# A change to a kernel

A Trainium2 kernel in raw Bass. Each change is traced through the code before it is run; then its result is given, and at the end why.

## The inputs

From the reference program:

~~~python
kernel_name = 'mk_xattn_ffn_d4_seqx_r8_612d60'
~~~

The reference program's inputs, by name, type and shape:

~~~text
x: float32 [8, 128, 128]
ctx_1024: float32 [8, 128, 128]
L0_xattn_wq_w: float32 [128, 128]
L0_xattn_wq_b: float32 [128]
L0_xattn_wk_w: float32 [128, 128]
L0_xattn_wk_b: float32 [128]
L0_xattn_wv_w: float32 [128, 128]
L0_xattn_wv_b: float32 [128]
L0_xattn_wo_w: float32 [128, 128]
L0_xattn_wo_b: float32 [128]
L0_ffn_Wg: float32 [128, 8]
L0_ffn_gamma: float32 [8, 128]
L0_ffn_beta: float32 [8, 128]
L0_ffn_W1: float32 [8, 128, 512]
L0_ffn_b1: float32 [8, 512]
L0_ffn_W2: float32 [8, 512, 128]
L0_ffn_b2: float32 [8, 128]
L1_xattn_Wk: float32 [128, 128]
L1_xattn_bk: float32 [128]
L1_xattn_Wv: float32 [128, 128]
L1_xattn_bv: float32 [128]
L1_xattn_Wq: float32 [16, 128, 128]
L1_xattn_bq: float32 [16, 128]
L1_xattn_Wo: float32 [2048, 128]
L1_xattn_bo: float32 [128]
L1_xattn_Wg: float32 [128, 512]
L1_xattn_bg: float32 [512]
L1_xattn_Wl: float32 [128, 512]
L1_xattn_bl: float32 [512]
L1_xattn_Wm: float32 [512, 128]
L1_xattn_bm: float32 [128]
L1_xattn_g1: float32 [128]
L1_xattn_b1: float32 [128]
L1_xattn_g2: float32 [128]
L1_xattn_b2: float32 [128]
L1_ffn_Wg: float32 [128, 16]
L1_ffn_bg: float32 [16]
L1_ffn_bias: float32 [16]
L1_ffn_W1: float32 [16, 128, 256]
L1_ffn_b1: float32 [16, 256]
L1_ffn_W2: float32 [16, 256, 128]
L1_ffn_b2: float32 [16, 128]
L2_xattn_Wq: float32 [128, 128]
L2_xattn_bq: float32 [128]
L2_xattn_Wk: float32 [128, 128]
L2_xattn_bk: float32 [128]
L2_xattn_Wv: float32 [128, 128]
L2_xattn_bv: float32 [128]
L2_xattn_Wo: float32 [128, 128]
L2_xattn_bo: float32 [128]
L2_ffn_router_w: float32 [8, 128]
L2_ffn_w_gate: float32 [8, 128, 512]
L2_ffn_w_up: float32 [8, 128, 512]
L2_ffn_w_down: float32 [8, 512, 128]
L3_xattn_w_sim: float32 [384]
L3_xattn_b_sim: float32 [1]
L3_xattn_W_qv: float32 [512, 128]
L3_xattn_b_qv: float32 [128]
L3_ffn_router_w: float32 [8, 128]
L3_ffn_router_b: float32 [8]
L3_ffn_w1: float32 [8, 128, 512]
L3_ffn_b1: float32 [8, 512]
L3_ffn_w2: float32 [8, 512, 128]
L3_ffn_b2: float32 [8, 128]
L3_ffn_gamma: float32 [128]
L3_ffn_beta: float32 [128]
~~~

## The kernel

This version passes the check below. Parts that the changes do not touch are left out, as marked.

~~~python
import concourse.bass as bass
from concourse import mybir
from contextlib import ExitStack
NB, P, D = 8, 128, 128
T = NB * P
H = 16
DH = D // H
E0, F0 = 8, 512
E1, F1 = 16, 256
E2, F2 = 8, 512
F3 = 512
FM = 512
# ... lines 13 to 31 left out
    for step in range(groups):
        for stage, positions, lag in order:
# ... lines 34 to 37 left out
def pipelined(eng, order, groups, iterations, close):
    for stage, n, back in stages(order, groups, True, False):
        stage(0, n)
    close()
    if iterations > 1:
        with eng.Fori(1, iterations) as it:
            for stage, n, back in stages(order, groups, True, True):
                stage(it - back, n)
            close()
    for stage, n, back in stages(order, groups, False, True):
        stage(iterations - 1, n)
    close()
class Steps:
    def __init__(self, eng, sem):
        self.eng, self.sem, self.n = eng, sem, 0
    def one(self):
        self.n += 1
        return 1
# ... lines 56 to 60 left out
def build(nc, x_in, ctx_in, ctxT_in, cols_in, rows_in, sq_in, w0_in, w1q_in, w1o_in, w1m_in, w1_in,
# ... lines 62 to 69 left out
    with ctx:
# ... lines 71 to 76 left out
        xnT = sb("xn_feat", [D, T])
        ctxT = sb("ctx_feat", [D, T])
        kT = sb("keys_feat", [D, T])
        qT = sb("queries_feat", [D, T])
        iv = sb("values_ctx", [P, NB, D])
        mv = sb("values_state", [P, NB, D])
        xm = iv
        ctx_tok = mv
        att = sb("att_tok", [P, NB, D])
# ... lines 86 to 109 left out
        hT = hT_all
        normed = scratch[:, 4:8, :].rearrange("p (s a) t -> p s (a t)", s=2)
        w_in = sb("weights_in", [P, 1024])
        w_hi = sb("weights_in_hi", [P, 2, 1024], F32R)
        w_lo = sb("weights_in_lo", [P, 2, 1024], F32R)
# ... lines 115 to 121 left out
        in_hi = sb("input_hi", [D, 2, T], F32R)
        in_lo = sb("input_lo", [D, 2, T], F32R)
# ... lines 124 to 198 left out
        def row(name):
            at, n = ROWS[name]
            return rows[:, at:at + n]
        def row_b(name):
            return row(name)[:, None, :].broadcast_to([P, NB, D])
        def w(name, i=0, n=None):
            at, size = SQS[name]
            return sq[:, at + i:at + i + (n or size)]
        banks = [ctx.enter_context(nc.psum_tensor(f"banks{i}", [P, 2, 512], F32)) for i in range(4)]
        bank = [banks[i // 2][:, i % 2, :] for i in range(8)]
# ... lines 209 to 231 left out
        norm_tok_ready = sem("norm_tok_ready")
        transposed = sem("transposed")
        feat_ready = sem("feat_ready")
# ... lines 235 to 283 left out
        input_ready = sem("input_ready")
# ... lines 285 to 288 left out
        w_in_ready = [sem("w_in_ready0"), sem("w_in_ready1")]
# ... lines 290 to 293 left out
        projected_act = sem("projected_act")
# ... lines 295 to 326 left out
        rows_wanted = sem("rows_wanted")
# ... lines 328 to 355 left out
        class FFN:
# ... lines 357 to 359 left out
            def w1(self, part, sub, fc):
                return part[:, sub, fc * P:(fc + 1) * P]
            def up(self, part, sub, fc):
# ... lines 363 to 370 left out
            def hidden_bank(self, n, k):
                return k % 3 if self.gated else (self.FC * n + k) % 4
# ... lines 373 to 379 stand in the diff
        class Experts(FFN):
# ... lines 381 to 387 stand in the diff
                self.sums_turned_at = (7, 1) if gated else (5, 1)
                self.cw_rows, self.turn_at, self.gamma = cw_rows, turn_at, gamma
                self.steps, self.plain = 2 * experts, plain
                self.new_from = self.plain // 2
                self.ring = 8 // self.FC
                self.lag = self.ring // 2
# ... lines 394 to 411 left out
            def hidden_bank(self, step, fc):
                k = step * self.FC + fc
                return k % 2 if self.gated else k % 4
# ... lines 415 to 421 stand in the diff
                k = step * self.FC + fc
                return self.at["hidden"] + (2 * k + (2 if up else 1) if self.gated else k + 1)
            def first_count(self, step, fc):
                return self.at["first"] + step * self.FC + fc + 1
            def gated_count(self, step, fc):
                return self.at["gated"] + step * self.FC + fc + 1
            def scaled_count(self, step, fc):
                return self.at["scaled"] + (step - self.plain) * self.FC + fc + 1
# ... lines 430 to 450 left out
        cw_rows1 = nc.dram_tensor("cw_rows1", [E1, T], F32).ap()
        cw_rows2 = nc.dram_tensor("cw_rows2", [E2, T], F32).ap()
        ffn0 = Experts(E0, F0, False, ACT.Relu, "b1_0", None, cw_rows0, 4, 2, "gamma0")
        ffn1 = Experts(E1, F1, False, ACT.Relu, "b1_1", ffn0, cw_rows1, 6, 3)
# ... lines 455 to 469 left out
        def _(sp):
# ... lines 471 to 482 left out
            def load_weights(source, f, sub):
# ... lines 484 to 486 left out
                sp.dma_start(w_in[:, 0:cut], source[:, 0:cut]).then_inc(w_in_loaded, 16)
                sp.wait_ge(w_out_free[sub], 1)
                sp.sem_inc(w_out_free[sub], -1)
                sp.dma_start(w_out[:, sub, 0:end - cut], source[:, cut:end]).then_inc(w_out_loaded[sub], 16)
            def load_mixed(source, f, meanwhile=None):
                cut, end = f.in_columns(), f.columns()
                def load_first(e):
                    sp.wait_ge(w_loaded_free, 1)
                    sp.sem_inc(w_loaded_free, -1)
                    sp.dma_start(w_in[:, 0:cut], source[e, :, 0:cut]).then_inc(w_in_loaded, 16)
                def load_second(e):
                    if e < 2:
                        sp.wait_ge(w_out_free[e], 1)
                        sp.sem_inc(w_out_free[e], -1)
                    elif e < f.new_from + 2:
                        sp.wait_ge(outputs_done, f.outputs_count(f.last_step(e - 2)))
                    else:
                        sp.wait_ge(w2_split, f.split_count(e - 2))
                    sp.dma_start(w_out[:, e % 2, 0:end - cut], source[e, :, cut:end])\
                        .then_inc(w_out_loaded[e % 2], 16)
# ... lines 507 to 514 left out
                for e in range(2):
                    load_first(e)
                    load_second(e)
                if meanwhile:
                    meanwhile()
# ... lines 520 to 527 stand in the diff
                sp.sem_inc(cw_stored, -16)
                load_wide(f.new_from)
# ... lines 530 to 537 stand in the diff
                    load_second(e)
                    if e >= f.new_from + 2:
# ... lines 540 to 561 left out
        def _(pool):
# ... lines 563 to 593 left out
            def inverse_roots(halves=(0, 1)):
                for half in halves:
                    four = slice(4 * half, 4 * half + 4)
                    pool.wait_ge(var_ready, 1)
                    pool.sem_inc(var_ready, -1)
                    pool.tensor_tensor(rstd[:, four], var_eps[:, four], neg_half[:, four], ALU.pow)\
                        .then_inc(rstd_ready, 1)
# ... lines 601 to 612 left out
            def low_first(e):
# ... lines 614 to 617 left out
                pool.sem_inc(w_in_ready[e], 1)
                pool.sem_inc(w_loaded_free, 1)
            def narrow_attention(prune):
                def spread_queries_keys(it, n):
# ... lines 622 to 634 left out
                    pool.tensor_copy(q_b_hi[:, at, :], qT[:, tok]).then_inc(st.sem, st.one())
# ... lines 636 to 678 left out
                def low_gates(it, n):
# ... lines 680 to 683 left out
                    pool.sem_inc(w_in_ready[0], 1)
# ... lines 685 to 706 left out
            def low_weights(lo, raw, hi, gamma):
                if gamma is not None:
                    pool.tensor_scalar(raw, raw, gamma, None, ALU.mult).then_inc(st.sem, st.one())
                    pool.wait_ge(st.sem, st.n)
                return pool.tensor_tensor(lo, raw, hi, ALU.subtract)
            def split_weights(f, sub, gamma=None):
                n = slice(0, f.in_columns())
                pool.wait_ge(w_in_loaded, 16)
                pool.sem_inc(w_in_loaded, -16)
                pool.wait_ge(w_in_free[sub], 1)
                pool.sem_inc(w_in_free[sub], -1)
                pool.tensor_scalar(w_hi[:, sub, n], w_in[:, n], 1.0 if gamma is None else gamma, None, ALU.mult)\
                    .then_inc(st.sem, st.one())
                pool.wait_ge(st.sem, st.n)
                low_weights(w_lo[:, sub, n], w_in[:, n], w_hi[:, sub, n], gamma).then_inc(st.sem, st.one())
                pool.wait_ge(st.sem, st.n)
                pool.sem_inc(w_in_ready[sub], 1)
                pool.sem_inc(w_loaded_free, 1)
                st.close()
            def mixed(f):
                def split_first(e):
                    n = slice(0, f.in_columns())
                    pool.wait_ge(w1_rounded, f.round_count(e))
                    low_weights(w_lo[:, e % 2, n], w_in[:, n], w_hi[:, e % 2, n],
                                col(f.gamma, e) if f.gamma else None).then_inc(st.sem, st.one())
                    pool.wait_ge(st.sem, st.n)
                    pool.sem_inc(w_in_ready[e % 2], 1)
# ... lines 734 to 748 left out
                def scale(s, fc):
                    (e, half), h = f.order[s], h_full[:, f.slot(s, fc), :]
                    pool.wait_ge(cw_wide_loaded[e % 2], f.wide_count(e))
# ... lines 752 to 759 stand in the diff
                    split_first(4)
                split_second(f.new_from)
                for s in range(f.plain, f.steps):
# ... lines 763 to 775 left out
            def mlp_rows():
                pool.wait_ge(rows_wanted, 1)
                pool.sem_inc(rows_wanted, -1)
                pool.tensor_tensor(mv[:, :, :], xm[:, :, :], row_b("bm1"), ALU.add).then_inc(rows_added, 1)
# ... lines 780 to 784 left out
            def wide_attention():
# ... lines 786 to 805 left out
                def mlp_weights(it, n):
# ... lines 807 to 819 left out
                    if n == 18:
                        pool.wait_ge(st.sem, st.n)
                        pool.sem_inc(w_in_ready[0], 1)
# ... lines 823 to 835 left out
            inverse_roots((0, 1, 1))
            mixed(ffn0)
            low_heads(wq1, wq_hi, wq_lo, 0, 1)
            inverse_roots((1,))
            wide_attention()
            inverse_roots((1,))
# ... lines 842 to 850 stand in the diff
            inverse_roots((1,))
            mixed(ffn2)
# ... lines 853 to 861 left out
            pool.wait_ge(rows_wanted, 1)
            pool.sem_inc(rows_wanted, -1)
# ... lines 864 to 872 left out
        def _(act):
            st = Steps(act, act_steps)
            def enter_halves(f, begun=False):
                def take(half):
                    act.wait_ge(transposed, 1)
# ... lines 878 to 888 stand in the diff
            def enter_narrow(prune):
                for half in range(2):
                    tokens = slice(half * 512, (half + 1) * 512)
                    act.wait_ge(keys_projected, 2 * prune + half + 1)
                    act.activation(in_hi[:, 0, tokens], bank[2 + half][:, :], ACT.Identity,
# ... lines 894 to 897 left out
            def take_state(half, at):
                act.wait_ge(transposed, 1)
                act.sem_inc(transposed, -1)
                act.activation(xnT[:, half * 512:(half + 1) * 512], bank[at][:, :], ACT.Copy).then_inc(feat_ready, 1)
# ... lines 902 to 919 left out
            def round_heads(raw, hi, k):
                act.activation(hi[k], head_group(raw, k), ACT.Copy).then_inc(attn_rounded, 1)
# ... lines 922 to 924 left out
            def enter_experts(half):
                act.wait_ge(transposed, 1)
                act.sem_inc(transposed, -1)
                tokens = slice(half * 512, (half + 1) * 512)
                act.activation(in_hi[:, 0, tokens], bank[6 + half][:, :], ACT.Copy).then_inc(input_hi_ready, 1)
            def take_router_tokens(half):
                act.wait_ge(transposed, 1)
                act.sem_inc(transposed, -1)
                act.activation(xnT[:, half * 512:(half + 1) * 512], bank[4 + 3 * half][:, :], ACT.Copy)\
                    .then_inc(feat_ready, 1)
            def evacuate_context_keys():
                for half in range(2):
                    act.wait_ge(projected_act, half + 1)
                    act.activation(kT[:, half * 512:(half + 1) * 512], bank[2 + half][:, :], ACT.Identity,
# ... lines 939 to 945 stand in the diff
                act.sem_inc(transposed, -1)
                tokens = slice(half * 512, (half + 1) * 512)
                act.activation(xnT[:, tokens], bank[4 + half][:, :], ACT.Copy).then_inc(feat_ready, 1)
                act.activation(in_hi[:, 0, tokens], bank[4 + half][:, :], ACT.Copy)\
                    .then_inc(input_hi_ready, 1)
            def wide_attention():
# ... lines 952 to 955 left out
                def round_headsT(it, n):
                    act.wait_ge(headsT_done, n + 1)
                    act.activation(headsT_hi[:, n % 2, :], bank[5][:, :], ACT.Copy).then_inc(headsT_hi_ready, 1)
                def queries(it, n):
# ... lines 960 to 969 left out
                def copy_sums(it, n):
                    act.wait_ge(wo_done, 1 + n // 16)
                    act.activation(y_wide, bank[6][:, :], ACT.Copy).then_inc(y_copied, 1)
                def exps(it, n):
# ... lines 974 to 978 left out
                            .then_inc(wide_probs_ready, 1)
                    act.activation(self_exp[:, n % 2, :], self_arg[:, n % 2, :], ACT.Exp)\
# ... lines 981 to 989 stand in the diff
                                (copy_sums, (15, 31), 6)], 32, 1, st.close)
            def router_exp():
# ... lines 992 to 1015 left out
            def mixed(f, before_sums=None):
# ... lines 1017 to 1025 left out
                def high_part(s, fc):
                    j = f.slot(s, fc)
                    act.wait_ge(weighted_ready, f.weighted_count(s, fc))
                    if f.gated:
                        act.activation(h_hi[:, j, :], bank[f.up_bank(s, fc)][:, :], ACT.Copy).then_inc(hi_ready, 1)
# ... lines 1031 to 1037 left out
                def round_first(e):
# ... lines 1039 to 1045 left out
                    else:
                        act.activation(w_hi[:, e % 2, n], w_in[:, n], ACT.Copy).then_inc(w1_rounded, 1)
                def round_second(e):
# ... lines 1049 to 1053 left out
                    act.activation(w2_hi[:, e % 2, n], w_out[:, e % 2, n], ACT.Copy).then_inc(w2_rounded, 1)
                def copy_weights():
                    for half in range(2):
                        act.wait_ge(cw_turned, f.at["turned"] + half + 1)
                        act.activation(cwT[0:f.E, half * 512:(half + 1) * 512],
                                       bank[f.turned[half]][0:f.E, :], ACT.Copy).then_inc(cw_rows_ready, 1)
                def copy_sums(half):
                    act.wait_ge(outputs_done, f.outputs_count(f.steps - 3 + 2 * half))
                    act.activation(y_feat[:, 4 * half:4 * half + 4, :], b4(f.sums[half]), ACT.Copy)\
                        .then_inc(sums_ready, 1)
                if f.gamma:
                    act.wait_ge(shift_ready, 2)
                for s in range(f.plain):
# ... lines 1067 to 1084 stand in the diff
                        for fc in range(4):
                            first_layer(s, fc)
                    elif f.FC == 2:
                        if s > f.plain:
# ... lines 1089 to 1115 left out
            act.activation(shift_copy, bank[3][:, :], ACT.Copy).then_inc(shift_copied, 1)
# ... lines 1117 to 1145 left out
            for g in range(2):
                act.wait_ge(x3_t, g + 1)
                act.activation(probT[:, 0, 4 * g:4 * g + 4, :], b4(g), ACT.Copy).then_inc(x3_te, 1)
            for g in range(2):
                act.wait_ge(x3_pv, g + 1)
                act.activation(kT[:, g * 512:(g + 1) * 512], bank[6 + g][:, :], ACT.Copy).then_inc(x3_pv_copied, 1)
# ... lines 1152 to 1154 left out
        def _(pe):
            def mm(o, l, rh, start=True, stop=True, **kw):
                return pe.matmul(o, l, rh, start=start, stop=stop, **kw)
            def keep_busy(at, products):
                for _ in range(products):
                    mm(bank[at][:, 0:P], ident[:, :], ident[:, :])
            def transpose_half(half, src, at):
                pe.wait_ge(norm_tok_ready, 1)
                pe.sem_inc(norm_tok_ready, -1)
# ... lines 1164 to 1169 left out
            def project(weight, src, at, halves=(0, 1), done=projected):
                for half in halves:
                    mm(bank[at + half][:, :], weight, src[:, half * 512:(half + 1) * 512])\
                        .then_inc(done, 1)
# ... lines 1174 to 1178 left out
            def split_products(o, left, right, start, stop):
                mm(o, left(LOW), right(HIGH), start=start, stop=False)
                mm(o, left(HIGH), right(LOW), start=False, stop=False)
                return mm(o, left(HIGH), right(HIGH), start=False, stop=stop)
# ... lines 1183 to 1188 left out
            def narrow_attention(prune):
# ... lines 1190 to 1198 left out
                def scores(it, n):
# ... lines 1200 to 1330 left out
            def wide_attention():
                def queries(it, n):
                    h, tokens = n % 16, slice(n // 16 * 512, n // 16 * 512 + 512)
                    if n % 16 == 0:
                        pe.wait_ge(input_ready, 1)
                        pe.sem_inc(input_ready, -1)
                    if n == 0:
                        pe.wait_ge(attn_split, 1)
                    elif n == 8:
                        pe.wait_ge(attn_split, 3)
                    split_products(bank[0][:, :], lambda part: head_part((wq_lo, wq_hi)[part], h),
                                   lambda part: (in_lo, in_hi)[part][:, 0, tokens], True, True)\
                        .then_inc(heads_q_done, 1)
                def turn_state(it, n):
                    transpose_half(1, xn, 5)
# ... lines 1346 to 1352 stand in the diff
                def own_sums(it, n):
                    if n == 0:
# ... lines 1355 to 1365 left out
                def scores(it, n):
# ... lines 1367 to 1408 left out
                        t = pe.transpose(b4(3)[:, i, :], y_wide[:, i * P:(i + 1) * P], ident[:, :])
                    t.then_inc(y_turned, 1)
# ... lines 1411 to 1446 stand in the diff
                        m.then_inc(h_done, 1)
                def output(half):
# ... lines 1449 to 1451 left out
                    keep_busy(6 + half if f.gated else 7, 4 + 5 * (half and f.gated))
# ... lines 1453 to 1456 left out
                    for t in range(4):
                        tokens = slice(t * P, (t + 1) * P)
# ... lines 1459 to 1474 left out
                if f.gated:
                    pe.wait_ge(feat_ready, 2)
                    pe.sem_inc(feat_ready, -2)
# ... lines 1478 to 1482 left out
                t.then_inc(sums_turned, 1)
            def mixed(f, b2, source, router):
# ... lines 1485 to 1497 stand in the diff
                    if e == 0:
                        pe.wait_ge(input_ready, 1)
                        pe.sem_inc(input_ready, -1)
                    tokens = slice(half * 512, (half + 1) * 512)
# ... lines 1502 to 1532 left out
                def routing():
                    pe.wait_ge(feat_ready, 2)
                    pe.sem_inc(feat_ready, -2)
                    route(router, f.E, xnT, f.logits)
                def turn_weights():
                    pe.wait_ge(cw_ready, 1)
                    pe.sem_inc(cw_ready, -1)
                    pe.wait_ge(logits_read, 1)
                    pe.sem_inc(logits_read, -1)
                    for half in range(2):
                        if f.gated and half == 1:
                            pe.wait_ge(outputs_read, f.read_count(0))
                        for i in range(4):
                            t = pe.transpose(b4(f.turned[half])[0:f.E, i, :], cw[:, 4 * half + i, 0:f.E],
                                             ident[:, :])
                        t.then_inc(cw_turned, 1)
                def plain_output(s):
                    e, half = f.order[s]
                    sub = e % 2
                    if half == 0:
                        pe.wait_ge(w_out_loaded[sub], 16)
                        pe.sem_inc(w_out_loaded[sub], -16)
                    if f.gated:
                        pe.wait_ge(gated_ready, f.gated_count(s, f.FC - 1))
                        if s in (1, 2):
                            pe.wait_ge(cw_rows_ready, f.at["turned"] + s)
                        if s == 3:
                            pe.wait_ge(outputs_read, f.read_count(1))
                    else:
                        pe.wait_ge(first_ready, f.first_count(s, f.FC - 1))
                        if s >= 2:
                            pe.wait_ge(outputs_read, f.read_count(s - 2))
                    for t in range(4):
                        for fc in range(f.FC):
                            m = mm(b4(f.plain_banks[s])[:, t, :], h_full[:, f.slot(s, fc), t * P:(t + 1) * P],
                                   f.w2(sub, fc), start=(fc == 0), stop=(fc == f.FC - 1))
                    m.then_inc(outputs_done, 1)
# ... lines 1570 to 1598 left out
                for s in range(f.steps + f.lag):
                    if s < f.steps:
                        hidden(s)
                    if s == 1 and f.gamma:
                        transpose_half(1, xn, 7)
                        plain_output(0)
                        pe.wait_ge(feat_ready, 2)
# ... lines 1606 to 1612 stand in the diff
                    if f.gamma and s == 2:
                        turn_weights()
# ... lines 1615 to 1628 stand in the diff
            pe.wait_ge(ctx_loaded, 16)
            project(w("wk0"), ctxT, 2, (0, 1), keys_projected)
            transpose_tiles(xn)
            pe.wait_ge(feat_ready, 1)
            pe.sem_inc(feat_ready, -1)
            project(w("wq0"), xnT, 6, (0,))
# ... lines 1635 to 1649 left out
            pe.wait_ge(feat_ready, 1)
            pe.sem_inc(feat_ready, -1)
# ... lines 1652 to 1660 left out
            pe.wait_ge(feat_ready, 1)
            pe.sem_inc(feat_ready, -1)
# ... lines 1663 to 1732 left out
        def _(dve):
            st = Steps(dve, dve_steps)
            def norm_stats(half, src, eps):
                batches = range(4 * half, 4 * half + 4)
                four = slice(4 * half, 4 * half + 4)
                dve.wait_ge(st.sem, st.n)
                for b in batches:
                    dve.bn_stats(stats[:, b, :], src[:, b, :]).then_inc(st.sem, st.one())
                dve.wait_ge(st.sem, st.n)
                for b in batches:
                    dve.bn_aggr(mean_var[:, b, :], stats[:, b, :]).then_inc(st.sem, st.one())
                dve.wait_ge(st.sem, st.n)
                dve.tensor_scalar(var_eps[:, four], mean_var[:, four, 1], eps, None, ALU.add)\
                    .then_inc(st.sem, st.one())
                dve.wait_ge(st.sem, st.n)
                dve.sem_inc(var_ready, 1)
            def norm_apply(half, src, dst, give=None, gamma=None, shift=None, meanwhile=None):
                batches = range(4 * half, 4 * half + 4)
                if gamma:
                    for b in batches:
                        dve.scalar_tensor_tensor(src[:, b, :], src[:, b, :], mean_var[:, b, 0:1],
                                                 row(gamma), ALU.subtract, ALU.mult)\
                            .then_inc(st.sem, st.one())
                    dve.wait_ge(st.sem, st.n)
                if meanwhile:
                    meanwhile()
                dve.wait_ge(rstd_ready, 1)
                dve.sem_inc(rstd_ready, -1)
                for b in batches:
                    if gamma:
                        dve.scalar_tensor_tensor(dst[:, b, :], src[:, b, :], rstd[:, b:b + 1], shift(b),
                                                 ALU.mult, ALU.add).then_inc(st.sem, st.one())
                    else:
                        dve.tensor_scalar(dst[:, b, :], src[:, b, :], mean_var[:, b, 0:1], rstd[:, b:b + 1],
                                          ALU.subtract, ALU.mult).then_inc(st.sem, st.one())
                dve.wait_ge(st.sem, st.n)
                if give:
                    dve.sem_inc(give, 1)
            def norm_half(half, src, dst, eps, *args):
                norm_stats(half, src, eps)
                norm_apply(half, src, dst, *args)
# ... lines 1774 to 1789 left out
            def split_keys(prune):
                for half in range(2):
                    tokens = slice(half * 512, (half + 1) * 512)
# ... lines 1793 to 1820 left out
            def narrow_attention(prune):
# ... lines 1822 to 1916 left out
                else:
                    pipelined(dve, [(inverse_sums, range(UNITS), 2), (maxima, range(UNITS), 0),
# ... lines 1919 to 1926 stand in the diff
                        dve.wait_ge(projected, 1)
                        dve.sem_inc(projected, -1)
                        dve.tensor_tensor(mv[:, 4 * half:4 * half + 4, :], b4(4 + half),
                                          row("bv1")[:, None, :].broadcast_to([P, 4, D]), ALU.add)\
                            .then_inc(state_values_ready, 1)
                def second_tokens(it, n):
                    split_input(1)
# ... lines 1934 to 1948 left out
                def weights(it, n):
# ... lines 1950 to 1959 left out
                def heads_out(it, n):
# ... lines 1961 to 1967 left out
                def residual(it, n):
# ... lines 1969 to 1973 left out
                    dve.tensor_tensor(att[:, four, :], xn[:, four, :], b4(3), ALU.add).then_inc(y_read, 1)
                    if n == 31:
                        dve.wait_ge(y_read, 2)
                def statistics(it, b):
                    dve.wait_ge(y_read, 1)
                    for i in (b, b + 1):
                        dve.bn_stats(stats[:, i, :], att[:, i, :]).then_inc(st.sem, st.one())
# ... lines 1981 to 1990 left out
                        dve.scalar_tensor_tensor(att[:, i, :], att[:, i, :], mean_var[:, i, 0:1], row("g1"),
                                                 ALU.subtract, ALU.mult).then_inc(st.sem, st.one())
                def scale(it, b):
# ... lines 1994 to 1997 left out
                    for i in (b, b + 1):
                        dve.scalar_tensor_tensor(xm[:, i, :], att[:, i, :], rstd[:, i:i + 1], row("be1"),
                                                 ALU.mult, ALU.add).then_inc(st.sem, st.one())
                    if b == 2:
# ... lines 2002 to 2011 stand in the diff
                dve.wait_ge(router_done, 1)
                dve.sem_inc(router_done, -1)
# ... lines 2014 to 2059 left out
            def split_input(half, src=xnT):
                tokens = slice(half * 512, (half + 1) * 512)
                dve.wait_ge(input_hi_ready, 1)
                dve.sem_inc(input_hi_ready, -1)
                dve.tensor_tensor(in_lo[:, 0, tokens], src[:, tokens], in_hi[:, 0, tokens],
                                  ALU.subtract).then_inc(input_ready, 1)
            def split_entry(half):
                tokens = slice(half * 512, (half + 1) * 512)
                dve.wait_ge(input_hi_ready, 1)
                dve.sem_inc(input_hi_ready, -1)
                dve.tensor_tensor(in_lo[:, 0, tokens], bank[6 + half][:, :], in_hi[:, 0, tokens],
                                  ALU.subtract).then_inc(input_ready, 1)
            def ffn(f, finish, between={}, before_last=None):
# ... lines 2073 to 2079 stand in the diff
                    dve.wait_ge(y_done, 1)
                    dve.sem_inc(y_done, -1)
                    if n % 2 == 1:
                        dve.sem_inc(w_out_free[n // 2], 1)
                    finish(2 * i + n // 2, n, b4(f.output_bank(n)))
                    dve.wait_ge(st.sem, st.n)
                    dve.sem_inc(y_free, 1)
# ... lines 2087 to 2094 stand in the diff
                    before_last(gate)
                    output(0, 1)
# ... lines 2097 to 2110 left out
            def mixed(f, biases, routed=None):
                def gate(s, fc):
                    dve.wait_ge(hidden_done, f.hidden_count(s, fc, True))
                    dve.wait_ge(first_ready, f.first_count(s, fc))
                    h = h_full[:, f.slot(s, fc), :]
                    dve.tensor_tensor(h, bank[f.up_bank(s, fc)][:, :], h, ALU.mult).then_inc(gated_ready, 1)
                def weigh(s, fc):
                    (e, half), h = f.order[s], h_full[:, f.slot(s, fc), :]
                    if f.gated:
                        up = bank[f.up_bank(s, fc)][:, :]
                        dve.wait_ge(hidden_done, f.hidden_count(s, fc, True))
                        dve.wait_ge(scaled_ready, f.scaled_count(s, fc))
                        dve.tensor_tensor(up, up, h, ALU.mult).then_inc(weighted_ready, 1)
                    else:
                        source = bank[f.hidden_bank(s, fc)][:, :]
# ... lines 2126 to 2140 left out
                def plain_output(s):
                    dve.wait_ge(outputs_done, f.outputs_count(s))
                    combine(*f.order[s], b4(f.plain_banks[s]))
                    dve.wait_ge(st.sem, st.n)
                    dve.sem_inc(outputs_read, 1)
# ... lines 2146 to 2227 left out
            norm_stats(1, x, 1e-5)
            split_input(0)
# ... lines 2230 to 2237 stand in the diff
                def gates():
                    gate(1, 1)
                    gate(1, 2)
                norm_apply(0, mv, x, None, "g2", x_of, gates)
                gate(1, 3)
                norm_stats(0, x, 1e-5)
                norm_apply(0, x, xn, norm_tok_ready)
# ... lines 2245 to 2269 left out
            def context_queries(g):
                tokens = slice(g * 512, (g + 1) * 512)
# ... lines 2272 to 2279 left out
            dve.sem_inc(rows_wanted, 1)
# ... lines 2281 to 2308 left out
            for g in range(2):
                tokens = slice(g * 512, (g + 1) * 512)
                dve.wait_ge(x3_pv_copied, g + 1)
                dve.tensor_tensor(normed[:, 0, tokens], xnT[:, tokens], kT[:, tokens], ALU.mult).then_inc(x3_feats, 1)
# ... lines 2313 to 2322 left out
            def split_tokens(half):
                tokens = slice(half * 512, (half + 1) * 512)
                dve.wait_ge(input_hi_ready, 1)
                dve.sem_inc(input_hi_ready, -1)
                dve.tensor_tensor(in_lo[:, 0, tokens], bank[ffn3.entry_bank(half)][:, :], in_hi[:, 0, tokens],
                                  ALU.subtract).then_inc(input_ready, 1)
# ... lines 2329 to 2373 left out
def kernel(**inputs):
# ... lines 2375 to 2382 left out
    def weights(a):
# ... lines 2384 to 2419 left out
    args = [nc.dram_tensor(k, v.shape, _mybir.dt.from_np(v.dtype), kind="ExternalInput").ap()
# ... lines 2421 to 2425 left out
~~~

## The check

Each version is built for the chip and then run in the instruction-level simulator with its race detector on. The run must end, and the outputs must be finite and agree with the reference within bounds. A version can fail by a data race, a semaphore race, a deadlock, NaN or inf, wrong values, a read of memory that it has not written, or a refusal by the build. The simulator fills memory that was never written with NaN and refuses most reads of bytes that still belong to an earlier tile.

## Change 1, to the kernel above

~~~diff
--- before.py
+++ after.py
@@ -373,7 +373,9 @@
             def second_half_at(self):
                 return (1, 0)
             def entry_bank(self, half):
-                return 7 if self.gated and self.E == 1 else self.output_bank(half)
+                return 7 if self.gated and self.E == 1 else 4 + 3 * half if self.FC == 2 else self.output_bank(half)
+            def up_bank(self, fc):
+                return 5 - fc % 3
             def output_bank(self, n):
                 return 6 + n % 2 if self.gated else 4 + n
         mlp1 = FFN(1, FM, True, ACT.Relu, "bg1", "bl1")
@@ -381,7 +383,7 @@
             def __init__(self, experts, width, gated, first, bias, before, cw_rows, plain, turn_at, gamma=None):
                 super().__init__(experts, width, gated, first, bias, None)
                 self.order = [divmod(s, 2) for s in range(2 * experts)]
-                if gamma or gated:
+                if gamma or self.FC == 2 or gated:
                     self.order[0:4] = [(0, 0), (1, 0), (0, 1), (1, 1)]
                 e = experts - 2
                 self.order[-4:] = [(e, 0), (e + 1, 0), (e, 1), (e + 1, 1)]
@@ -415,7 +417,7 @@
             def up_bank(self, step, fc):
                 return 2 + fc
             def second_half_at(self):
-                return (1, 0)
+                return (2, 0) if self.FC == 2 else (1, 0)
             def slot(self, step, fc):
                 return step % self.ring * self.FC + fc
             def hidden_count(self, step, fc, up=False):
@@ -520,8 +522,6 @@
                 load_first(2)
                 if not f.gamma:
                     load_first(3)
-                if not f.gamma and not f.gated:
-                    load_second(2)
                 sp.wait_ge(cw_rows_ready, f.at["turned"] + 2)
                 sp.dma_start(f.cw_rows, cwT[0:f.E, :]).then_inc(cw_stored, 16)
                 sp.wait_ge(cw_stored, 16)
@@ -530,8 +530,7 @@
                 load_wide(f.new_from + 1)
                 if f.gamma:
                     load_first(3)
-                if f.gamma or f.gated:
-                    load_second(2)
+                load_second(2)
                 load_second(3)
                 for e in range(4, f.E):
                     load_first(e)
@@ -752,8 +751,6 @@
                     pool.wait_ge(first_ready, f.first_count(s, fc))
                     pool.tensor_tensor(h, h, cw_wide[:, e % 2, half * 512:(half + 1) * 512], ALU.mult)\
                         .then_inc(scaled_ready, 1)
-                if not f.gamma and not f.gated:
-                    split_weights(f, 1)
                 split_first(2)
                 split_first(3)
                 if f.new_from > 2:
@@ -842,9 +839,11 @@
             mlp_rows()
             pool.memset(scratch[:, 8:10, :], 0.0).then_inc(st.sem, st.one())
             pool.wait_ge(st.sem, st.n)
-            inverse_roots((0, 0, 1))
+            inverse_roots((0,))
             split_weights(ffn1, 0)
-            inverse_roots((1,))
+            inverse_roots((0,))
+            split_weights(ffn1, 1)
+            inverse_roots((1, 1))
             mixed(ffn1)
             narrow_attention(True)
             split_weights(ffn2, 1)
@@ -878,11 +877,10 @@
                     act.sem_inc(transposed, -1)
                     tokens = slice(half * 512, (half + 1) * 512)
                     source = bank[f.entry_bank(half)][:, :]
+                    act.activation(xnT[:, tokens], source, ACT.Copy).then_inc(feat_ready, 1)
                     act.activation(in_hi[:, 0, tokens], source, ACT.Copy).then_inc(st.sem, st.one())
-                    act.activation(xnT[:, tokens], source, ACT.Copy).then_inc(st.sem, st.one())
                     act.wait_ge(st.sem, st.n)
                     act.sem_inc(input_hi_ready, 1)
-                    act.sem_inc(feat_ready, 1)
                 if not begun:
                     take(0)
                 return take
@@ -939,7 +937,7 @@
                                    bias=col("bk1")).then_inc(keys_ready, 1)
             def evacuate_state_keys(it, half):
                 act.wait_ge(projected_act, half + 3)
-                act.activation(qT[:, half * 512:(half + 1) * 512], bank[2 + half][:, :], ACT.Identity,
+                act.activation(qT[:, half * 512:(half + 1) * 512], bank[2 + 4 * half][:, :], ACT.Identity,
                                bias=col("bk1")).then_inc(keys_ready, 1)
             def take_tokens(it, half):
                 act.wait_ge(transposed, 1)
@@ -981,9 +979,9 @@
                         .then_inc(wide_probs_ready, 1)
                 def enter_mlp(it, n):
                     enter_halves(mlp1)
-                pipelined(act, [(take_tokens, (1,), 0), (enter_mlp, (0,), 35),
+                pipelined(act, [(enter_mlp, (0,), 35),
                                 (copy_probsT, range(32), 3), (exps, range(32), 2), (copy_own, range(32), 1),
-                                (queries, range(32), 0), (evacuate_state_keys, (1,), 0),
+                                (queries, range(32), 0), (take_tokens, (1,), 0), (evacuate_state_keys, (1,), 1),
                                 (lambda it, n: round_heads(wo1, wo_hi, 0), (2,), 0),
                                 (lambda it, n: round_heads(wq1, wq_hi, 1), (4,), 0),
                                 (lambda it, n: round_heads(wo1, wo_hi, 1), (6,), 0), (round_headsT, range(32), 4),
@@ -1067,18 +1065,18 @@
                     if f.gamma and s == 2:
                         take_router_tokens(1)
                         enter_experts(1)
-                    if s == 2:
+                    if s == (4 if f.FC == 2 else 2):
                         router_exp()
                     for fc in range(f.FC):
                         if tokens_in and (s, fc) == f.second_half_at():
                             tokens_in(1)
                         first_layer(s, fc)
+                    if s == (5 if f.FC == 2 else f.turn_at):
+                        copy_weights()
                     if s in (2, 3):
                         round_first(s)
                     if s == 5:
                         round_first(4)
-                    if s == f.turn_at:
-                        copy_weights()
                 round_second(f.new_from)
                 for s in range(f.plain, f.steps):
                     if f.gated:
@@ -1346,7 +1344,7 @@
                 def state_rest(it, n):
                     pe.wait_ge(feat_ready, 1)
                     pe.sem_inc(feat_ready, -1)
-                    project(w("wk1"), xnT, 2, (1,), projected_act)
+                    project(w("wk1"), xnT, 5, (1,), projected_act)
                     project_tok(w("wv1"), xnT, 4, (0,))
                     pe.wait_ge(keys_ready, 4)
                     project_tok(w("wv1"), xnT, 4, (1,))
@@ -1411,36 +1409,51 @@
                 def enter_mlp(it, n):
                     pe.wait_ge(wide_max_ready, 32)
                     transpose_half(0, iv, mlp1.entry_bank(0))
-                pipelined(pe, [(queries, range(32), 0), (turn_state, (0,), 0), (own_sums, range(32), 1),
+                def first_gates(it, n):
+                    pe.wait_ge(w_in_ready[0], 1)
+                    pe.sem_inc(w_in_ready[0], -1)
+                    pe.wait_ge(input_ready, 1)
+                    pe.sem_inc(input_ready, -1)
+                    mlp_gate(0, 0)
+                    mlp_gate(0, 1)
+                pipelined(pe, [(queries, range(32), 0), (turn_state, (0,), 1), (own_sums, range(32), 1),
                                (output, range(32), 6), (turn_heads, range(32), 4), (turn_own, range(32), 1),
                                (values, range(32), 3), (turn_sums, (15, 31), 7), (turn, range(32), 2),
-                               (scores, range(32), 0), (state_rest, (0,), 1), (enter_mlp, (0,), 34)],
+                               (scores, range(32), 0), (state_rest, (0,), 2), (enter_mlp, (0,), 34),
+                               (first_gates, (0,), 36)],
                           32, 1, lambda: None)
+            def mlp_gate(half, fc):
+                tokens = slice(half * 512, (half + 1) * 512)
+                return split_products(bank[mlp1.hidden_bank(half, fc)][:, :],
+                                      lambda part: mlp1.w1((w_lo, w_hi)[part], 0, fc),
+                                      lambda part: (in_lo, in_hi)[part][:, 0, tokens], True, True)
             def route(weight, experts, src, at=7):
                 for b in range(NB):
                     m = mm(bank[at][:, b * experts:(b + 1) * experts], src[:, b * P:(b + 1) * P], weight)
                 m.then_inc(router_done, 1)
             def ffn(f, source):
                 def hidden(half):
-                    if half == 0:
+                    if half == 0 and not f.gated:
                         pe.wait_ge(w_in_ready[0], 1)
                         pe.sem_inc(w_in_ready[0], -1)
-                    pe.wait_ge(input_ready, 1)
-                    pe.sem_inc(input_ready, -1)
+                    if half == 1 or not f.gated:
+                        pe.wait_ge(input_ready, 1)
+                        pe.sem_inc(input_ready, -1)
                     tokens = slice(half * 512, (half + 1) * 512)
                     for fc in range(f.FC):
                         if f.gated and fc == 3:
                             if half == 0:
-                                keep_busy(6, 5)
+                                keep_busy(6, 3)
                             pe.wait_ge(h_ready, 1)
                         at_bank = f.hidden_bank(half, fc)
-                        m = split_products(bank[at_bank][:, :],
-                                           lambda part: f.w1((w_lo, w_hi)[part], 0, fc),
-                                           lambda part: (in_lo, in_hi)[part][:, 0, tokens], True, True)
+                        if not f.gated or half == 1 or fc >= 2:
+                            m = split_products(bank[at_bank][:, :],
+                                               lambda part: f.w1((w_lo, w_hi)[part], 0, fc),
+                                               lambda part: (in_lo, in_hi)[part][:, 0, tokens], True, True)
                         if f.gated:
-                            if half == 0 and fc == 0:
+                            if half == 0 and fc == 2:
                                 pe.wait_ge(y_read, 2)
-                            m = split_products(bank[3 + at_bank][:, :],
+                            m = split_products(bank[f.up_bank(fc)][:, :],
                                                lambda part: f.up((w_lo, w_hi)[part], 0, fc),
                                                lambda part: (in_lo, in_hi)[part][:, 0, tokens],
                                                True, True)
@@ -1485,13 +1498,16 @@
                 def hidden(s):
                     e, half = f.order[s]
                     sub = e % 2
-                    if s == 0 and not f.gated and not f.gamma:
+                    if s == 0 and f.FC == 2:
                         transpose_half(0, source, f.entry_bank(0))
-                    if s == 1 and not f.gamma and not f.gated:
-                        keep_busy(6, 8)
+                        keep_busy(6, 12)
+                    if s == 2 and f.FC == 2:
+                        keep_busy(4, 14)
                         transpose_half(1, source, f.entry_bank(1))
-                    if s < 2 and not f.gamma and (s == 0 or not f.gated):
-                        keep_busy(0 if f.gated else 6, (16, 7)[s] if not f.gated else 3)
+                        routing()
+                        keep_busy(0, 2)
+                    if s == 0 and f.gated:
+                        keep_busy(0, 3)
                     if half == 0:
                         pe.wait_ge(w_in_ready[sub], 1)
                         pe.sem_inc(w_in_ready[sub], -1)
@@ -1606,7 +1622,7 @@
                         transpose_half(1, source, 7)
                         routing()
                         plain_output(1)
-                    elif s == 1:
+                    elif s == 1 and f.gated:
                         routing()
                     if f.gamma and s < 2:
                         continue
@@ -1615,14 +1631,17 @@
                         continue
                     if s == f.turn_at and f.gated:
                         turn_weights()
-                    if f.lag <= s < f.lag + f.plain:
+                    if f.FC == 2 and s == 5:
+                        turn_weights()
+                    if f.FC == 2 and s < f.lag + 4:
+                        for step in {1: (0, 1), 5: (2, 3)}.get(s, ()):
+                            plain_output(step)
+                    elif f.lag <= s < f.lag + f.plain:
                         plain_output(s - f.lag)
                     elif s >= f.lag + f.plain:
                         output(s - f.lag)
                     if f.FC == 2 and s == f.steps:
                         turn_sums(f, 0)
-                    if s == f.turn_at and not f.gated and not f.gamma:
-                        turn_weights()
             pe.wait_ge(consts_pe, 1)
             pe.sem_inc(consts_pe, -1)
             pe.wait_ge(sq_loaded, 16)
@@ -1919,8 +1938,6 @@
                                     (rest_queries, (0,), 0), (first_norm, (0,), 17), (second_stats, (0,), 18),
                                     (scale_out, range(1, UNITS, 2), 3),
                                     (copy_both, range(UNITS), 2), (first_output, (0,), 15)], UNITS, 1, st.close)
-            def mlp_norm(half, *args):
-                norm_half(half, att, xm, 1e-6, norm_tok_ready, "g1", lambda b: row("be1"), *args)
             def wide_attention():
                 def state_values(it, n):
                     for half in range(2):
@@ -2002,10 +2019,10 @@
                         dve.wait_ge(st.sem, st.n)
                         dve.sem_inc(norm_tok_ready, 1)
                 st.close()
-                pipelined(dve, [(heads_out, range(32), 4), (weights, range(32), 3), (state_values, (0,), 2),
+                pipelined(dve, [(heads_out, range(32), 4), (weights, range(32), 3), (state_values, (0,), 3),
+                                (lambda it, n: split_input(0), (0,), 35),
                                 (maxima, range(32), 1), (low_headsT, range(32), 4), (second_tokens, (0,), 2),
                                 (residual, (15, 31), 7),
-                                (lambda it, n: split_input(0), (0,), 37),
                                 (statistics, (0, 2), 23), (variance, (0,), 26), (centre, (0, 2), 27),
                                 (scale, (0, 2), 30)], 32, 1, st.close)
             def route(experts, biases, give=(), at=7):
@@ -2073,7 +2090,7 @@
                 def gate(half, fc):
                     dve.wait_ge(g_done, 1)
                     dve.sem_inc(g_done, -1)
-                    h, up = hT[:, half, fc, :], bank[3 + f.hidden_bank(half, fc)][:, :]
+                    h, up = hT[:, half, fc, :], bank[f.up_bank(fc)][:, :]
                     dve.scalar_tensor_tensor(h, up, col(f.up_bias, fc), h, ALU.add, ALU.mult)\
                         .then_inc(h_ready, 1)
                 def output(i, n):
@@ -2087,8 +2104,12 @@
                 order = [(output, range(4), 1)]
                 st.close()
                 if f.gated:
-                    for fc in range(f.FC):
-                        gate(0, fc)
+                    norm_stats(1, att, 1e-6)
+                    gate(0, 0)
+                    gate(0, 1)
+                    norm_apply(1, att, xm, norm_tok_ready, "g1", lambda b: row("be1"), lambda: gate(0, 2))
+                    dve.sem_inc(rows_wanted, 1)
+                    gate(0, 3)
                     split_input(1)
                     between[0]()
                     output(0, 0)
@@ -2230,8 +2251,6 @@
             copy_values(iv, 6, "bv1", context_values_copied)
             norm_apply(1, x, xn, norm_tok_ready)
             wide_attention()
-            mlp_norm(1)
-            dve.sem_inc(rows_wanted, 1)
             def first_block_norm(gate):
                 norm_stats(0, mv, 1e-6)
                 gate(1, 0)
~~~

### Trace

1. Hunks in order.
 - `entry_bank`: `FC == 2` gets 4 and 7. New `FFN.up_bank` is `5 - fc % 3`.
 - `Experts.order` for `FC == 2` interleaves experts 0 and 1; `second_half_at` becomes (2, 0).
 - SP: `load_second(2)` always follows the cw store.
 - Pool: `split_weights(ffn1, 1)` moves ahead of `mixed(ffn1)`, between root calls.
 - ACT: `take` copies xnT first and raises `feat_ready` on it; state keys half 1 read bank 6; `take_tokens` and `evacuate_state_keys` shift; `router_exp` and `copy_weights` move to s=4 and s=5.
 - PE: `state_rest` one step later with keys in bank 6; `first_gates` at lag 36; new up banks; the ffn1 schedule of transposes, routing, plain outputs and `turn_weights`.
 - DVE: `split_input(0)` at lag 35, `state_values` at lag 3; the second-half MLP norm moves between gates.

2. Does the attention start still run? PE step 1 issues `turn_state` into bank 5. ACT step 1 takes bank 5 after `queries(1)`. PE step 2 runs `project(w("wk1"), xnT, 5, (1,), ...)`, so `bank[at + half]` = bank 6; ACT step 2 reads `bank[2 + 4 * half]`, also 6. PE waits `keys_ready` 4 before reusing bank 5. The first `output` comes at step 6, behind that wait. Bank 6 earlier held context values; `copy_values(iv, 6, ...)` precedes the norm that `turn_state` awaits, so that read is behind PE. DVE `state_values` is at step 3, and `values(0)` on PE is also step 3; the printed DVE order puts it before `maxima(2)`, whose scores come from PE step 2. No cycle appears.

3. Can `first_gates` overwrite banks 0 and 1 too early? It takes `input_ready`, raised by DVE at step 35 after ACT's `enter_mlp` at its step 35. ACT by then has passed every `queries`, `exps`, `copy_own` and `copy_probsT`, whose last trips are steps 31 to 34. DVE has passed `maxima(31)` and `heads_out(31)`. The Trainium skill says ScalarE and VectorE queues are strict FIFO, so earlier reads are behind this signal. Two earlier `input_ready` credits are spent by `queries` at n=0 and n=16, so the third is the MLP's. `w_in_ready[0]` is consumed once here and skipped in `hidden` by `not f.gated`.

4. New up banks: fc 0..3 give 5, 4, 3, 5. Bank 3 holds `b4(3)` of the residual; `y_read` 2 is awaited at fc=2, the first use of bank 3. Bank 5 held headsT; its ACT and DVE reads feed `output(31)`, queued on PE before `hidden(0)`, whose exact waits are left out. fc=3 reuses 0 and 5 after `h_ready` 1, that is, after `gate(0, 0)`. Half 1 starts on `input_ready`, which DVE raises after `gate(0, 3)`. `gate` and PE use the same function, so producer and consumer agree.

5. Does the norm placed around the gates deadlock? `gate(0, 2)` needs PE fc=2, which needs only `y_read` 2 from the pipeline. `norm_apply` then needs Pool's `inverse_roots((1,))` after its `wide_attention()`, before `mlp_rows()`. `rows_wanted` is raised afterwards, in Pool's order. `hidden` contains no half-1 transpose, and ACT's second half for FFN is at (1, 0), after all half-0 layers; PE's call line is left out. The arguments of the deleted `mlp_norm` match those of the new `norm_apply` in order.

6. Pool roots: DVE produces variances mv half 0, x half 0 in `first_block_norm`, later half 1 twice. Pool serves 0, splits expert 0, serves 0, splits expert 1, serves 1 and 1. Expert 1's load follows `load_second(0)`, which needs `w_out_free[0]`, raised at `output(0, 1)`. That comes after `before_last(gate)`, which of Pool's roots needs only the two half-0 ones. So Pool's wait is reachable.

7. ffn1: FC=2, ring=4, lag=2, plain=6, new_from=3. Steps are (0,0), (1,0), (0,1), (1,1), (2,0), (2,1). At s=1 PE emits plain outputs 0 and 1; w_out for both subs is awaited at half 0. At s=2 it transposes half 1 into bank 7 and routes after `feat_ready` 2. ACT's `tokens_in(1)` sits at (2, 0), after first layers of steps 0 and 1, so those reads of banks 0 to 3 precede `feat_ready` 2; `keep_busy(0, 2)` is closed by that.

8. Does `keep_busy(4, 14)` or bank 7 hit live data? Half 0's bank 4 was read before `input_ready` for `hidden(0)`. `plain_banks`, `turned` and `logits` are left out. Outputs 0 and 1 being live at s=2 would be damaged if either lay in 4 or 7. The changed entry banks and busy bank all avoid 5 and 6, so printed lines give no conflict.

9. Does the early `feat_ready` let routing write a bank ACT still reads? ACT's second read of `source`, bank 7, follows that signal. The Trainium skill warns that a PE write meeting an ACT read in one bank and quadrant is an error. This fires only if `f.logits` is 7. In the gamma layer PE transposes into bank 7 and calls `routing()` immediately, with `enter_experts(1)` reading bank 7 unawaited, which suggests logits elsewhere for that layer. For ffn1 the value is not printed.

10. xnT in `split_input`: the xnT copy precedes the in_hi copy on ACT, and `input_hi_ready` follows the latter's completion. FIFO order closes it.

11. ffn1 cycle at s=5: PE runs `hidden(5)`, `turn_weights()`, outputs 2 and 3. ACT's `copy_weights` follows `first_layer(5)`, then `round_first(4)`. SP needs both cw rows, then output counts for the last steps of experts 0 and 1, steps 2 and 3, which PE issues at s=5; then it loads expert 4. Output 4 comes at s=6, after `load_second(2)`. cw needs routing at s=2 and `router_exp` at s=4, after half 1 is in. The chain ends.

12. Nothing certain fails. The riskiest access is routing's write after the early `feat_ready`; the bank it uses is unseen, while the gamma layer's sequence points away from bank 7. The `first_gates` writes are closed by `input_ready`. The forecast is a pass, with a PSUM race as the main alternative.

Verdict before the run: it passes the check (chance of passing: 66 in 100).

### Result

The version passed the check.

## Why change 1 passed

A near version deadlocked:

~~~text
DeadlockException: Deadlock detected!
simulate(): machine quiescent with 6 timeline(s) still parked — deadlock:
  Core 0: ACT waits for SP, SP waits for ACT.
  Core 0: ACT is stuck at I-2394 (EventSemaphore, just before kernel.py:1045): w_in_loaded (Sem109) is 0 and must be >= 16. SP I-162 (DMACopy, kernel.py:498) would add 16, but comes 7 instructions after I-151, where SP is stuck; 20 more instructions would add to it.
  Core 0: SP is stuck at I-151 (DMACopy, kernel.py:526): cw_rows_ready (Sem222) is 2 and must be >= 4. ACT I-2398 (Activation, kernel.py:1056) would add 1, but comes 2 instructions after I-2394, where ACT is stuck; 3 more instructions would add to it.
[cut]
~~~

From that version to this one:

~~~diff
--- before.py
+++ after.py
@@ -1072,10 +1072,10 @@
                             tokens_in(1)
                         first_layer(s, fc)
+                    if s == (5 if f.FC == 2 else f.turn_at):
+                        copy_weights()
                     if s in (2, 3):
                         round_first(s)
                     if s == 5:
                         round_first(4)
-                    if s == (5 if f.FC == 2 else f.turn_at):
-                        copy_weights()
                 round_second(f.new_from)
                 for s in range(f.plain, f.steps):
~~~

The easiest break is the order inside ACT's plain loop at s = 5 of the `FC == 2` layer, where two calls now meet: `copy_weights()` and `round_first(4)`. SP loads expert 4 late. It first passes `sp.wait_ge(cw_rows_ready, f.at["turned"] + 2)`, and only afterwards reaches `load_first(e)` for e = 4. The two `cw_rows_ready` increments come from `copy_weights()`. So the copies must precede any ACT wait for expert 4's weights.

This version keeps that order: `if s == (5 if f.FC == 2 else f.turn_at): copy_weights()` stands before `round_first(4)`.

The near version had the same two calls reversed, and its message shows the cycle. ACT is stuck at I-2394 with `w_in_loaded` 0, needing 16; SP I-162 would add 16. SP is stuck at I-151 with `cw_rows_ready` 2, needing 4; ACT I-2398, two instructions after I-2394, would add 1. I-2394 is likely the wait in `round_first`, whose opening lines are left out.

The original kernel copied at `turn_at` = 3, two steps before `round_first(4)`, so the order at s = 5 did not matter there. The rule comes from the code and message: on one queue, an increment behind a blocked wait cannot release it.

The trace in hindsight. The forecast was right. Step 11 decided it: "ACT's `copy_weights` follows `first_layer(5)`, then `round_first(4)`", with SP needing both cw rows before expert 4. Its last steps for experts 0 and 1, 2 and 3, recount correctly.

Step 8 is false in "The changed entry banks and busy bank all avoid 5 and 6": the change adds `keep_busy(6, 12)` at s = 0, which writes bank 6. It precedes outputs 0 and 1 at s = 1.

Step 4 leaves the exact waits on bank 5 to unprinted lines, and does not close bank 4, used at fc = 1. Step 5 rests on an unprinted PE call. Steps 8 and 9 rest on unprinted `plain_banks`, `turned` and `logits`; step 9 infers from the gamma layer. The pass shows no conflict there in the simulator; the chip is not run.

To carry over. When a publishing step moves later in one engine's loop, compare it with every wait in the same iteration: if the awaited load is issued by a queue that first needs the published value, the publication must come first.
